# A change to a kernel

A Trainium2 kernel in raw Bass. Each change is traced through the code before it is run; then its result is given, and at the end why.

## The inputs

The reference program's inputs, by name, type and shape:

~~~text
x: float32 [4, 1024, 256]
ctx_1024: float32 [4, 77, 256]
_lenS2: int32 [4]
L0_attn_ln_w: float32 [256]
L0_attn_ln_b: float32 [256]
L0_attn_Wq: float32 [256, 256]
L0_attn_Wk: float32 [256, 256]
L0_attn_Wv: float32 [256, 512]
L0_attn_conv_q: float32 [256, 4]
L0_attn_conv_k: float32 [256, 4]
L0_attn_conv_v: float32 [512, 4]
L0_attn_Wb: float32 [256, 4]
L0_attn_Wa: float32 [256, 4]
L0_attn_A_log: float32 [4]
L0_attn_dt_bias: float32 [4]
L0_attn_Wg: float32 [256, 512]
L0_attn_norm_w: float32 [128]
L0_attn_Wo: float32 [512, 256]
L0_xattn_Wq: float32 [256, 1024]
L0_xattn_Wk: float32 [256, 1024]
L0_xattn_Wv: float32 [256, 1024]
L0_xattn_Wo: float32 [1024, 256]
L0_xattn_q_norm_w: float32 [64]
L0_xattn_k_norm_w: float32 [64]
L0_ffn_router_w: float32 [8, 256]
L0_ffn_gate_w: float32 [8, 256, 512]
L0_ffn_gate_b: float32 [8, 512]
L0_ffn_up_w: float32 [8, 256, 512]
L0_ffn_up_b: float32 [8, 512]
L0_ffn_down_w: float32 [8, 512, 256]
L0_ffn_down_b: float32 [8, 256]
~~~

## The kernel

This version passes the check below. Parts that the changes do not touch are left out, as marked.

~~~python
from contextlib import ExitStack, contextmanager
import numpy as np
import concourse.bass as bass
from concourse import mybir
P = 128
F32 = mybir.dt.float32
I32 = mybir.dt.int32
ALU = mybir.AluOpType
ACT = mybir.ActivationFunctionType
AX_X = mybir.AxisListType.X
BATCH, SEQ, D = 4, 1024, 256
KD = D // P
TILES = BATCH * SEQ // P
BLK = 4
BT = BLK * P
BLOCKS = TILES // BLK
H, HK, HV, TAPS = 4, 64, 128, 4
DK, DV = H * HK, H * HV
QKV = 2 * DK + DV
CHUNKS = SEQ // P
EPS = 1e-5
NORM_EPS = 1e-6
# ... lines 23 to 28 stand in the diff
C_NM0 = 5 * P
C_LEV = 6 * P
LEVELS = 7
C_BLK = C_LEV + (LEVELS - 1) * P // 2
C_LT = C_BLK + 2
# ... lines 34 to 36 left out
C_N = C_LOW + NE * NE
# ... lines 38 to 60 left out
    def sem(name):
        taken.append(nc.alloc_semaphore(name=name))
        return taken[-1]
# ... lines 64 to 66 left out
def project_stage(nc, a, s):
    with ExitStack() as ctx:
        sb = lambda n, shape: ctx.enter_context(nc.sbuf_tensor(n, shape, F32))
        bank = lambda n: ctx.enter_context(nc.psum_tensor(n, [P, 512], F32))
        sem = ctx.enter_context(stage_semaphores(nc))
# ... lines 72 to 76 left out
        con = sb("con1", [P, C_N])
# ... lines 78 to 84 left out
        eps = sb("eps1", [P, 2])
        zeros = sb("zeros1", [P, NCT, TAPS - 1])
        xin = [sb(f"xin{b}", [P, BLK, D]) for b in range(2)]
        stats = sb("stats1", [P, BLK, 6])
        mv = sb("mv1", [P, BLK, 2])
        rstd = sb("rstd1", [P, BLK])
# ... lines 91 to 114 left out
        sd_done = sem("sd_done")
# ... lines 116 to 129 left out
        ss_done = sem("ss_done")
# ... lines 131 to 144 left out
        def _(sp):
            sp.dma_start(con[:], a["consts"]).then_inc(weights_in, 16)
            for k, w in enumerate((a["L0_attn_Wq"], a["L0_attn_Wk"], a["L0_attn_Wv"])):
                lo = (0, DK, 2 * DK)[k]
# ... lines 149 to 154 left out
            for k, w in enumerate((a["L0_attn_conv_q"], a["L0_attn_conv_k"], a["L0_attn_conv_v"])):
                lo, n = (0, DK // P, 2 * DK // P)[k], w.shape[0] // P
# ... lines 157 to 385 left out
def delta_stage(nc, a, s):
    with ExitStack() as ctx:
        sb = lambda n, shape: ctx.enter_context(nc.sbuf_tensor(n, shape, F32))
        bank = lambda n: ctx.enter_context(nc.psum_tensor(n, [P, 512], F32))
        sem = ctx.enter_context(stage_semaphores(nc))
        G = range(BATCH)
        per = lambda n, shape: [sb(f"{n}{b}", shape) for b in G]
        con = sb("con2", [P, C_N])
        w_o = sb("w_o", [P, H, D])
        norm_w = sb("norm_w", [P, 1])
        eps = sb("eps2", [P, 1])
# ... lines 397 to 418 left out
        stats = per("stats2_", [P, 6])
        mv = per("mv2_", [P, 2])
        rstd = per("rstd2_", [P, 1])
        x1t = per("x1t", [P, D])
        X, Qs, Pm, Am, og, ogT = g_gt, E, Em, Eb, bb, u
        A = [bank(f"psA{b}") for b in G]
        B = [bank(f"psB{b}") for b in G]
# ... lines 426 to 444 left out
        ident = con[:, C_ID:C_ID + P]
        rows = lambda slot: slice(HK * (slot // 2), HK * (slot // 2) + HK)
# ... lines 447 to 640 left out
        def _(act):
            act.wait_ge(weights_in, 48)
            act.wait_ge(set_up, 1 + BATCH)
            with act.Fori(0, CHUNKS) as c:
# ... lines 645 to 677 left out
                for b in G:
                    act.wait_ge(o_done, at(b))
                    act.wait_ge(s_done, at(b))
                    for k in range(H):
                        bk = (A, B)[k // 2][b]
                        q = nc.scalar.activation(og[b][:, k, :], bk[:, (k % 2) * P:(k % 2 + 1) * P], ACT.Square,
                                                 accum_out=ssum[b][:, k:k + 1])
# ... lines 685 to 696 left out
        def _(dve):
            dve.wait_ge(weights_in, 48)
            with dve.Fori(0, CHUNKS) as c:
# ... lines 700 to 740 left out
                for b in G:
# ... lines 742 to 745 left out
                    for k in range(H):
                        bk, h = (A, B)[k // 2][b], head(k)
# ... lines 748 to 761 left out
                for b in G:
                    dve.wait_ge(rs_done, at(b))
                    dve.wait_ge(gx_in[b], c * 32 + 32)
                    for k in range(H):
                        bk, h = (A, B)[k // 2][b], head(k)
# ... lines 767 to 782 left out
                for b in G:
                    dve.wait_ge(sd_done, at(b))
                    nc.vector.reciprocal(rstd[b][:], rstd[b][:]).then_inc(r_done, 1)
                for b in G:
                    dve.wait_ge(r_done, at(b))
                    nc.vector.tensor_scalar(x1t[b][:], x1t[b][:], mv[b][:, 0:1], rstd[b][:, 0:1],
                                            ALU.subtract, ALU.mult).then_inc(x1_done, 1)
def context_stage(nc, a, s):
    with ExitStack() as ctx:
        sb = lambda n, shape: ctx.enter_context(nc.sbuf_tensor(n, shape, F32))
        bank = lambda n: ctx.enter_context(nc.psum_tensor(n, [P, 512], F32))
        sem = ctx.enter_context(stage_semaphores(nc))
        XJ = XW // P
        con = sb("con3", [P, C_N])
        w_k = sb("xw_k", [P, KD, XW])
        w_v = sb("xw_v", [P, KD, XW])
        nw = sb("xnw", [P, 2])
        eps = sb("eps3", [P, 1])
        cx = sb("cx", [P, D])
        cxT = sb("cxT", [P, KD, CTX])
        k_sb = sb("k_sb", [P, XW])
# ... lines 804 to 810 stand in the diff
        madd = sb("madd3", [P, CTX])
        ps_c = bank("ps_c")
        ps_k = [bank(f"ps_k{h}") for h in range(2)]
        ps_v = [bank(f"ps_v{h}") for h in range(2)]
        ps_kT = [bank(f"ps_kT{h}") for h in range(2)]
        (weights_in, ctx_in, set_up, nw_done, cxT_done, cxT_sb, k_done, v_done, k_out, sq_done, ss_done, sd_done,
         r_done, rm_done, len_done, valid_done, m_half, madd_done, k_scaled, kT_done, kT_sb, v_sb_done, stored) = [
            sem(f"c_{n}") for n in
            ("weights_in ctx_in set_up nw_done cxT_done cxT_sb k_done v_done k_out sq_done ss_done sd_done r_done "
             "rm_done len_done valid_done m_half madd_done k_scaled kT_done kT_sb v_sb_done stored").split()]
        block = ctx.enter_context(nc.Block())
        ident = con[:, C_ID:C_ID + P]
        @block.sync
        def _(sp):
            sp.dma_start(con[:], a["consts"]).then_inc(weights_in, 16)
# ... lines 826 to 831 left out
            with sp.Fori(0, BATCH) as b:
# ... lines 833 to 835 left out
                sp.dma_start(ctx_len[:], a["_lenS2"].rearrange("(b a) -> b a", a=1)[bass.ds(b, 1), :]
                             .broadcast_to([P, 1])).then_inc(ctx_in, 16)
                sp.wait_ge(kT_sb, 2 * b + 2)
                sp.dma_start(s["kT"][b], kT[:]).then_inc(stored, 16)
                sp.wait_ge(v_sb_done, 2 * b + 2)
                sp.dma_start(s["v"][b], v_sb[0:CTX, :]).then_inc(stored, 16)
                sp.wait_ge(madd_done, b + 1)
                sp.dma_start(s["madd"][b], madd[:]).then_inc(stored, 16)
            sp.wait_ge(stored, 48 * BATCH)
# ... lines 845 to 850 stand in the diff
            with pe.Fori(0, BATCH) as b:
                pe.wait_ge(ctx_in, b * 32 + 32)
                pe.wait_ge(cxT_sb, b)
                for c in range(KD):
                    mm = pe.transpose(ps_c[:, c * P:c * P + CTX], cx[0:CTX, c * P:(c + 1) * P],
                                      con[0:CTX, C_ID:C_ID + CTX])
# ... lines 857 to 871 left out
                pe.wait_ge(kT_sb, 2 * b)
                for j in range(XJ):
                    mm = pe.transpose(ps_kT[j // 4][:, (j % 4) * P:(j % 4) * P + CTX],
                                      k_sb[0:CTX, j * P:(j + 1) * P], con[0:CTX, C_ID:C_ID + CTX])
# ... lines 876 to 882 stand in the diff
                act.wait_ge(v_done, b)
                nc.scalar.activation(cxT[:], ps_c[:, 0:KD * P].rearrange("p (c j) -> p c j", c=KD)[:, :, 0:CTX],
                                     ACT.Copy).then_inc(cxT_sb, 1)
                act.wait_ge(k_done, b + 1)
                act.wait_ge(kT_done, b)
                act.wait_ge(ss_done, b)
                for h in range(2):
                    nc.scalar.activation(k_sb[0:CTX, h * 512:(h + 1) * 512], ps_k[h][0:CTX, :], ACT.Copy
# ... lines 891 to 895 left out
                for h in range(2):
                    nc.scalar.activation(v_sb[0:CTX, h * 512:(h + 1) * 512], ps_v[h][0:CTX, :], ACT.Copy
                                         ).then_inc(v_sb_done, 1)
                act.wait_ge(ss_done, b + 1)
                nc.scalar.activation(ss[0:CTX, :], ss[0:CTX, :], ACT.Sqrt, bias=eps[0:CTX, 0:1], scale=1.0 / XD
# ... lines 901 to 907 stand in the diff
        def _(dve):
            dve.wait_ge(weights_in, 16 * 7)
            nc.vector.tensor_tensor(nw[:, 0:1], nw[:, 0:1], nw[:, 1:2], ALU.mult).then_inc(nw_done, 1)
            with dve.Fori(0, BATCH) as b:
# ... lines 912 to 914 left out
                nc.vector.tensor_tensor(valid[:], con[:, C_COL:C_COL + 1], len_f[:], ALU.is_lt
                                        ).then_inc(valid_done, 1)
                dve.wait_ge(stored, b * 48)
# ... lines 918 to 924 stand in the diff
                                        ALU.add).then_inc(ss_done, 1)
                dve.wait_ge(sd_done, b + 1)
                nc.vector.reciprocal(ss[0:CTX, :], ss[0:CTX, :]).then_inc(r_done, 1)
                dve.wait_ge(r_done, b + 1)
# ... lines 929 to 932 left out
                v = k_sb[0:CTX, :].rearrange("p (h d) -> p h d", d=XD)
                nc.vector.tensor_tensor(v, v, ss[0:CTX, :].unsqueeze(2).broadcast_to([CTX, XH, XD]), ALU.mult
                                        ).then_inc(k_scaled, 1)
def cross_stage(nc, a, s):
    with ExitStack() as ctx:
        sb = lambda n, shape: ctx.enter_context(nc.sbuf_tensor(n, shape, F32))
        bank = lambda n: ctx.enter_context(nc.psum_tensor(n, [P, 512], F32))
        sem = ctx.enter_context(stage_semaphores(nc))
        T = range(BLK)
# ... lines 942 to 956 stand in the diff
        qT = sb("qT", [P, XJ, BT])
        q2 = [sb(f"q2_{k}", [P, BT]) for k in range(2)]
# ... lines 959 to 997 stand in the diff
            sp.dma_start(w_q[:], a["L0_xattn_Wq"].rearrange("(k p) n -> p k n", p=P)).then_inc(weights_in, 16)
            sp.dma_start(w_o[:], a["L0_xattn_Wo"].rearrange("(k p) n -> p k n", p=P)).then_inc(weights_in, 16)
# ... lines 1000 to 1250 stand in the diff
        sem = ctx.enter_context(stage_semaphores(nc))
        con = sb("con5", [P, C_N])
        lg = sb("lg5", [P, TILES, NE])
        pr = sb("pr", [P, TILES, NE])
# ... lines 1255 to 1274 left out
        loaded, steps, shifted, exped, picked, counted, tot_done, placed = [
# ... lines 1276 to 1303 left out
        def _(dve):
# ... lines 1305 to 1309 left out
            V = nc.vector
# ... lines 1311 to 1335 left out
            for e in range(NE):
                sc = V.tensor_tensor_scan(cum[:, e, :], con[:, C_ONE:C_ONE + TILES], tot[:, :, e], 0.0,
# ... lines 1338 to 1381 left out
def expert_stage(nc, a, s):
    with ExitStack() as ctx:
        sb = lambda n, shape, dt=F32: ctx.enter_context(nc.sbuf_tensor(n, shape, dt))
        bank = lambda n: ctx.enter_context(nc.psum_tensor(n, [P, 512], F32))
        sem = ctx.enter_context(stage_semaphores(nc))
# ... lines 1387 to 1390 left out
        ident = sb("ident6", [P, P])
# ... lines 1392 to 1442 left out
            def store(t):
                q, m, j = t
                row = s["ys"][j]
                sp.wait_ge(o_done[q], m + 1)
                sp.dma_start(row, o[q][:]).then_inc(o_out[q], 16)
# ... lines 1448 to 1564 left out
def combine_stage(nc, a, s, out):
    with ExitStack() as ctx:
        sb = lambda n, shape, dt=F32: ctx.enter_context(nc.sbuf_tensor(n, shape, dt))
        sem = ctx.enter_context(stage_semaphores(nc))
# ... lines 1569 to 1571 left out
        x2 = [sb(f"x2_7{q}", [P, D]) for q in r_]
# ... lines 1573 to 1576 left out
        stats = [sb(f"stats7_{q}", [P, 6]) for q in r_]
        mv = [sb(f"mv7_{q}", [P, 2]) for q in r_]
        rstd = [sb(f"rstd7_{q}", [P, 1]) for q in r_]
        eps = sb("eps7", [P, 1])
        set_up, seen, dseen = sem("f_set_up"), sem("f_seen"), sem("f_dseen")
        x_in, y_in, idx_done, wt_done, a_done, b_done, st_done, mv_done, sd_done, r_done, z_done, z_out = [
# ... lines 1583 to 1622 left out
        def _(dve):
            with dve.Fori(0, TILES // R) as i:
# ... lines 1625 to 1638 left out
                for q in r_:
                    dve.wait_ge(b_done[q], i + 1)
                    nc.vector.bn_stats(stats[q][:], x2[q][:]).then_inc(st_done[q], 1)
                for q in r_:
                    dve.wait_ge(st_done[q], i + 1)
                    nc.vector.sem_inc(dseen, 1)
                    nc.vector.bn_aggr(mv[q][:], stats[q][:]).then_inc(mv_done[q], 1)
                for q in r_:
                    dve.wait_ge(sd_done[q], i + 1)
                    nc.vector.reciprocal(rstd[q][:], rstd[q][:]).then_inc(r_done[q], 1)
                for q in r_:
                    dve.wait_ge(r_done[q], i + 1)
                    dve.wait_ge(z_out[q], i * 16)
                    nc.vector.tensor_scalar(z[q][:], x2[q][:], mv[q][:, 0:1], rstd[q][:, 0:1],
                                            ALU.subtract, ALU.mult).then_inc(z_done[q], 1)
def build(nc, a, out, stages=99):
    dram = lambda n, shape: nc.dram_tensor(n, shape, F32, kind="Internal").ap()
    s = {
# ... lines 1657 to 1663 stand in the diff
        "lg": dram("lg", [TILES, P, NE]),
        "xs": dram("xs", [FT + 1, P, D]),
        "ys": dram("ys", [FT, P, D]),
    }
# ... lines 1668 to 1700 left out
~~~

## The check

Each version is built for the chip and then run in the instruction-level simulator with its race detector on. The run must end, and the outputs must be finite and agree with the reference within bounds. A version can fail by a data race, a semaphore race, a deadlock, NaN or inf, wrong values, a read of memory that it has not written, or a refusal by the build. The simulator fills memory that was never written with NaN and refuses most reads of bytes that still belong to an earlier tile.

## Change 1, to the kernel above

~~~diff
--- before.py
+++ after.py
@@ -23,6 +23,7 @@
 DECAY_FLOOR = -200.0
 XH, XD, CTX = 16, 64, 77
 XW = XH * XD
+KC = CTX + CTX % 2
 NE, FF = 8, 512
 FT = (TILES * P * 2) // P + NE - 1
 C_ID, C_LE, C_GT, C_GE, C_ONE = 0, P, 2 * P, 3 * P, 4 * P
@@ -804,7 +805,7 @@
         k_sq = sb("k_sq", [P, XW])
         v_sb = sb("v_sb", [P, XW])
         ss = sb("ss3", [P, XH])
-        kT = sb("kT3", [P, XJ, CTX])
+        kT = sb("kT3", [P, XJ, KC])
         ctx_len = ctx.enter_context(nc.sbuf_tensor("ctx_len", [P, 1], I32))
         len_f = sb("len_f", [P, 1])
         valid = sb("valid", [P, 1])
@@ -845,6 +846,7 @@
         @block.gpsimd
         def _(pool):
             nc.gpsimd.memset(eps[:], EPS).then_inc(set_up, 1)
+            nc.gpsimd.memset(kT[:, :, CTX:KC], 0.0).then_inc(set_up, 1)
         @block.tensor
         def _(pe):
             pe.wait_ge(weights_in, 16 * 7)
@@ -876,7 +878,7 @@
                 mm.then_inc(kT_done, 1)
         @block.scalar
         def _(act):
-            act.wait_ge(set_up, 1)
+            act.wait_ge(set_up, 2)
             act.wait_ge(nw_done, 1)
             with act.Fori(0, BATCH) as b:
                 act.wait_ge(cxT_done, b + 1)
@@ -901,7 +903,7 @@
                                      ).then_inc(sd_done, 1)
                 act.wait_ge(kT_done, b + 1)
                 for h in range(2):
-                    nc.scalar.activation(kT[:, 4 * h:4 * h + 4, :],
+                    nc.scalar.activation(kT[:, 4 * h:4 * h + 4, 0:CTX],
                                          ps_kT[h][:].rearrange("p (c j) -> p c j", c=4)[:, :, 0:CTX],
                                          ACT.Copy, scale=nw[:, 0:1]).then_inc(kT_sb, 1)
         @block.vector
@@ -918,7 +920,7 @@
                 nc.vector.tensor_scalar(madd[:], con[:, C_IOTA:C_IOTA + CTX], len_f[:, 0:1], None, ALU.is_lt
                                         ).then_inc(m_half, 1)
                 dve.wait_ge(m_half, b + 1)
-                nc.vector.tensor_scalar(madd[:], madd[:], -1.0, 1e9, ALU.add, ALU.mult).then_inc(madd_done, 1)
+                nc.vector.tensor_scalar(madd[:], madd[:], -1.0, 1e30, ALU.add, ALU.mult).then_inc(madd_done, 1)
                 dve.wait_ge(sq_done, b + 1)
                 dve.wait_ge(k_scaled, b)
                 nc.vector.tensor_reduce(ss[0:CTX, :], k_sq[0:CTX, :].rearrange("p (h d) -> p h d", d=XD), AX_X,
@@ -942,15 +944,16 @@
         XJ = XW // P
         per = lambda n, shape: [sb(f"{n}{t}", shape) for t in T]
         x1_v = s["x1"].rearrange("(n t) p d -> n p t d", t=BLK)
-        x2_v = s["x2"]
+        x2_v = s["x2"].rearrange("(n t) p d -> n p t d", t=BLK)
+        lg_v = s["lg"].rearrange("(n t) p e -> n p t e", t=BLK)
         con = sb("con4", [P, C_N])
         w_q = sb("xw_q", [P, KD, XW])
         w_o = sb("xw_o", [P, XJ, D])
         w_r = sb("w_r", [P, KD, NE])
         eps = sb("eps4", [P, 2])
         zeros = sb("zeros4", [P, D])
-        x1b = sb("x1b", [P, BLK, D])
-        kT = sb("kT4", [P, XJ, CTX])
+        x1b = [sb(f"x1b{k}", [P, BLK, D]) for k in range(2)]
+        kT = sb("kT4", [P, XJ, KC])
         v = sb("v4", [P, XW])
         madd = sb("madd4", [P, CTX])
         x1T = sb("x1T", [P, KD, BT])
@@ -959,39 +962,56 @@
         rq = sb("rq", [P, BLK, XH])
         sc = per("sc", [P, XH, CTX])
         mx = per("mx", [P, XH])
+        nb = per("nb", [P, XH])
+        den = per("den", [P, XH])
         aT = per("aT", [P, XH, P])
         on = per("on", [P, XW])
-        onT = per("onT", [P, XJ, P])
-        x2t = per("x2t", [P, D])
-        x2T = per("x2T", [P, KD, P])
-        lg = per("lg", [P, NE])
-        stats = per("stats4_", [P, 6])
-        mv = per("mv4_", [P, 2])
-        rstd = per("rstd4_", [P, 1])
+        onT = [aT[t][:, 0:XJ, :] for t in T]
+        x2t = sb("x2t", [P, BLK, D])
+        x2T = sb("x2T", [P, BLK, KD, P])
+        lg = sb("lg4", [P, BLK, NE])
+        stats = sb("stats4", [P, BLK, 6])
+        mv = sb("mv4", [P, BLK, 2])
+        rstd = sb("rstd4", [P, BLK])
         A = [bank(f"xA{t}") for t in T]
         B = [bank(f"xB{t}") for t in T]
-        J, SS = (A[2], A[3]), B[0]
+        J, SS, XT, LG = (A[2], A[3]), B[0], (B[1], B[2]), B[3]
         weights_in = sem("x_weights_in")
-        x1_in = sem("x_x1_in")
+        x1_in = [sem(f"x_x1_in{k}") for k in range(2)]
         kv_in = sem("x_kv_in")
         zero_out = sem("x_zero_out")
+        x2_out = sem("x_x2_out")
+        lg_out = sem("x_lg_out")
         qp_done = [sem(f"x_qp_done{k}") for k in range(2)]
         q_sb = [sem(f"x_q_sb{k}") for k in range(2)]
         q2_done = [sem(f"x_q2_done{k}") for k in range(2)]
         ss_done = [sem(f"x_ss_done{k}") for k in range(2)]
-        x2_out = [sem(f"x_x2_out{t}") for t in T]
         sc_sb = [sem(f"x_sc_sb{t}") for t in T]
         aT_a = [sem(f"x_aT_a{t}") for t in T]
         aT_b = [sem(f"x_aT_b{t}") for t in T]
-        names = ("set_up x1T_done x1T_sb rq_sd rq_done sc_done masked mx_done shifted exp_done sum_done "
+        names = ("set_up x1T_done x1T_sb rq_sd rq_done sc_done mx_done nb_done exp_done "
                  "rs_done aT_done pv_done on_done onT_done onT_a onT_b wo_done y_done st_done st_seen "
                  "mv_done sd_done r_done x2_done x2T_done x2T_sb lg_done lg_sb").split()
-        (set_up, x1T_done, x1T_sb, rq_sd, rq_done, sc_done, masked, mx_done, shifted, exp_done, sum_done,
+        (set_up, x1T_done, x1T_sb, rq_sd, rq_done, sc_done, mx_done, nb_done, exp_done,
          rs_done, aT_done, pv_done, on_done, onT_done, onT_a, onT_b, wo_done, y_done, st_done, st_seen,
          mv_done, sd_done, r_done, x2_done, x2T_done, x2T_sb, lg_done, lg_sb) = [sem(f"x_{n}") for n in names]
         block = ctx.enter_context(nc.Block())
         ident = con[:, C_ID:C_ID + P]
         HX = XJ // 2
+        at_j = XJ // 2
+        lg_j = at_j + 2
+        def blocks(eng, queries, attend, norm):
+            def pair(i, last):
+                attend(i, 0, i * 2)
+                norm(i * 2)
+                queries(i * 2 + 1, 1, i, True)
+                attend(i, 1, i * 2 + 1)
+                norm(i * 2 + 1)
+                queries(i * 2 + 2, 0, i + 1, not last)
+            queries(0, 0, 0, False)
+            with eng.Fori(0, BATCH - 1) as i:
+                pair(i, False)
+            pair(BATCH - 1, True)
         @block.sync
         def _(sp):
             sp.dma_start(con[:], a["consts"]).then_inc(weights_in, 16)
@@ -1000,251 +1020,289 @@
             for c in range(KD):
                 sp.dma_start(w_r[:, c, :], a["L0_ffn_router_w"].rearrange("e (k p) -> p k e", p=P)[:, c, :],
                              allow_slow_non_contiguous=True).then_inc(weights_in, 16)
+            def load_kv(i):
+                sp.dma_start(kT[:], s["kT"][i]).then_inc(kv_in, 16)
+                sp.dma_start(v[0:CTX, :], s["v"][i]).then_inc(kv_in, 16)
+                sp.dma_start(madd[:], s["madd"][i]).then_inc(kv_in, 16)
+            def store(n):
+                sp.wait_ge(x2_done, n * BLK + BLK)
+                sp.dma_start(x2_v[n], x2t[:]).then_inc(x2_out, 16)
+                sp.wait_ge(lg_sb, n + 1)
+                sp.dma_start(lg_v[n], lg[:]).then_inc(lg_out, 16)
+            sp.dma_start(x1b[0][:], x1_v[0]).then_inc(x1_in[0], 16)
+            load_kv(0)
             sp.wait_ge(set_up, 3)
             sp.dma_start(s["xs"].rearrange("t p d -> p t d"), zeros[:].unsqueeze(1).broadcast_to([P, FT + 1, D])
                          ).then_inc(zero_out, 16)
-            with sp.Fori(0, BATCH) as i:
-                for half in range(2):
-                    n = i * 2 + half
-                    sp.wait_ge(y_done, n * BLK)
-                    sp.dma_start(x1b[:], x1_v[n]).then_inc(x1_in, 16)
-                    if half == 0:
-                        sp.wait_ge(pv_done, n * BLK)
-                        sp.wait_ge(masked, n * BLK)
-                        sp.dma_start(kT[:], s["kT"][i]).then_inc(kv_in, 16)
-                        sp.dma_start(v[0:CTX, :], s["v"][i]).then_inc(kv_in, 16)
-                        sp.dma_start(madd[:], s["madd"][i]).then_inc(kv_in, 16)
+            def pair(i, last):
+                n = i * 2
+                sp.wait_ge(y_done, n * BLK)
+                sp.dma_start(x1b[1][:], x1_v[n + 1]).then_inc(x1_in[1], 16)
+                store(n)
+                if not last:
+                    sp.wait_ge(y_done, n * BLK + BLK)
+                    sp.dma_start(x1b[0][:], x1_v[n + 2]).then_inc(x1_in[0], 16)
+                    sp.wait_ge(pv_done, n * BLK + 2 * BLK)
+                    load_kv(i + 1)
+                store(n + 1)
+            with sp.Fori(0, BATCH - 1) as i:
+                pair(i, False)
+            pair(BATCH - 1, True)
             sp.wait_ge(zero_out, 16)
+            sp.wait_ge(x2_out, 16 * BLOCKS)
+            sp.wait_ge(lg_out, 16 * BLOCKS)
         @block.gpsimd
         def _(pool):
             nc.gpsimd.memset(eps[:, 0:1], EPS).then_inc(set_up, 1)
             nc.gpsimd.memset(eps[:, 1:2], XD * EPS).then_inc(set_up, 1)
             nc.gpsimd.memset(zeros[:], 0.0).then_inc(set_up, 1)
-            with pool.Fori(0, BATCH) as i:
-                for half in range(2):
-                    n = i * 2 + half
-                    at = lambda t: n * BLK + t + 1
-                    for j in range(XJ):
-                        pool.wait_ge(q_sb[j % 2], n * HX + j // 2 + 1)
-                        pool.wait_ge(ss_done[j % 2], n * HX + j // 2)
-                        nc.gpsimd.tensor_tensor(q2[j % 2][:], qT[:, j, :], qT[:, j, :], ALU.mult
-                                                ).then_inc(q2_done[j % 2], 1)
-                    pool.wait_ge(kv_in, i * 48 + 48)
-                    for t in T:
-                        pool.wait_ge(sc_sb[t], n * 2 + 2)
-                        nc.gpsimd.tensor_tensor(sc[t][:], sc[t][:], madd[:].unsqueeze(1).broadcast_to([P, XH, CTX]),
-                                                ALU.add).then_inc(masked, 1)
-                    for t in T:
-                        pool.wait_ge(mx_done, at(t))
-                        nc.gpsimd.tensor_tensor(sc[t][:], sc[t][:], mx[t][:].unsqueeze(2).broadcast_to([P, XH, CTX]),
-                                                ALU.subtract).then_inc(shifted, 1)
-                    for t in T:
-                        pool.wait_ge(x2_done, at(t))
-                        pool.dma_start(x2_v[n * BLK + t], x2t[t][:]).then_inc(x2_out[t], 16)
-                    for t in T:
-                        pool.wait_ge(lg_sb, at(t))
-                        pool.dma_start(s["lg"][n * BLK + t], lg[t][:]).then_inc(x2_out[t], 16)
-            for t in T:
-                pool.wait_ge(x2_out[t], 32 * BLOCKS)
+            with pool.Fori(0, BLOCKS) as m:
+                for j in range(XJ):
+                    pool.wait_ge(q_sb[j % 2], m * HX + j // 2 + 1)
+                    pool.wait_ge(ss_done[j % 2], m * HX + j // 2)
+                    nc.gpsimd.tensor_tensor(q2[j % 2][:], qT[:, j, :], qT[:, j, :], ALU.mult
+                                            ).then_inc(q2_done[j % 2], 1)
         @block.tensor
         def _(pe):
             pe.wait_ge(weights_in, 16 * 5)
-            with pe.Fori(0, BATCH) as i:
-                for half in range(2):
-                    n = i * 2 + half
-                    at = lambda t: n * BLK + t + 1
-                    pe.wait_ge(x1_in, n * 16 + 16)
-                    pe.wait_ge(lg_sb, n * BLK)
-                    pe.wait_ge(x2T_sb, n * BLK)
+            def x2_turned(n):
+                pe.wait_ge(x2_done, n * BLK + BLK)
+                for t in T:
                     for c in range(KD):
-                        for t in T:
-                            mm = pe.transpose(A[c][:, t * P:(t + 1) * P], x1b[:, t, c * P:(c + 1) * P], ident)
-                    mm.then_inc(x1T_done, 1)
-                    pe.wait_ge(x1T_sb, n * KD + KD)
-                    def sums(j):
-                        pe.wait_ge(q2_done[j % 2], n * HX + j // 2 + 1)
-                        for t in T:
-                            mm = pe.matmul(SS[:, t * XH + 2 * j:t * XH + 2 * j + 2], q2[j % 2][:, t * P:(t + 1) * P],
-                                           con[:, C_BLK:C_BLK + 2], start=True, stop=True)
-                        mm.then_inc(ss_done[j % 2], 1)
-                    for j in range(XJ):
-                        pe.wait_ge(q_sb[j % 2], n * HX + j // 2)
-                        for c in range(KD):
-                            mm = pe.matmul(J[j % 2][:], w_q[:, c, j * P:(j + 1) * P], x1T[:, c, :],
-                                           start=c == 0, stop=c == KD - 1)
-                        mm.then_inc(qp_done[j % 2], 1)
-                        if j >= 2:
-                            sums(j - 2)
-                    for j in (XJ - 2, XJ - 1):
-                        sums(j)
-                    pe.wait_ge(kv_in, i * 48 + 48)
-                    pe.wait_ge(q_sb[1], n * HX + HX)
-                    pe.wait_ge(rq_sd, n + 1)
+                        lo = (t % 2) * D + c * P
+                        mm = pe.transpose(XT[t // 2][:, lo:lo + P], x2t[:, t, c * P:(c + 1) * P], ident)
+                mm.then_inc(x2T_done, 1)
+            def logits(n):
+                pe.wait_ge(x2T_sb, n * 2 + 2)
+                for t in T:
+                    for c in range(KD):
+                        mm = pe.matmul(LG[:, t * NE:(t + 1) * NE], x2T[:, t, c, :], w_r[:, c, :], start=c == 0,
+                                       stop=c == KD - 1)
+                mm.then_inc(lg_done, 1)
+            def queries(m, b, use, tail):
+                first, after_last = isinstance(m, int) and m == 0, isinstance(m, int) and m == BLOCKS
+                if after_last:
+                    x2_turned(m - 1)
+                    logits(m - 1)
+                    return
+                pe.wait_ge(x1_in[b], use * 16 + 16)
+                if not first:
+                    pe.wait_ge(y_done, m * BLK)
+                for c in range(KD):
+                    for t in T:
+                        mm = pe.transpose(A[c][:, t * P:(t + 1) * P], x1b[b][:, t, c * P:(c + 1) * P], ident)
+                mm.then_inc(x1T_done, 1)
+                pe.wait_ge(x1T_sb, m * KD + KD)
+                def sums(j):
+                    pe.wait_ge(q2_done[j % 2], m * HX + j // 2 + 1)
+                    for t in T:
+                        slots = SS[:, t * XH + 8 * (j // 4):t * XH + 8 * (j // 4) + 8].rearrange("p (r a) -> p r a", r=2)
+                        mm = pe.matmul(slots[:, :, j % 4], q2[j % 2][:, t * P:(t + 1) * P],
+                                       con[:, C_BLK:C_BLK + 2], start=True, stop=True)
+                    mm.then_inc(ss_done[j % 2], 1)
+                for j in range(XJ):
+                    if not (first and j < 2):
+                        pe.wait_ge(q_sb[j % 2], m * HX + j // 2)
+                    for c in range(KD):
+                        mm = pe.matmul(J[j % 2][:], w_q[:, c, j * P:(j + 1) * P], x1T[:, c, :],
+                                       start=c == 0, stop=c == KD - 1)
+                    mm.then_inc(qp_done[j % 2], 1)
+                    if j >= 2:
+                        sums(j - 2)
+                    if tail and j == at_j:
+                        x2_turned(m - 1)
+                    if tail and j == lg_j:
+                        logits(m - 1)
+                for j in (XJ - 2, XJ - 1):
+                    sums(j)
+            def attend(i, half, n):
+                at = lambda t: n * BLK + t + 1
+                pe.wait_ge(kv_in, i * 48 + 48)
+                pe.wait_ge(q_sb[1], n * HX + HX)
+                pe.wait_ge(rq_sd, n + 1)
+                pe.wait_ge(lg_sb, n)
+                for g in range(2):
+                    for t in T:
+                        if g:
+                            pe.wait_ge(sc_sb[t], n * 2 + 1)
+                        for tt in range(4):
+                            for r, bk in enumerate((A[t], B[t])):
+                                rows = slice(r * XD, (r + 1) * XD)
+                                mm = pe.matmul(bk[:, tt * KC:(tt + 1) * KC],
+                                               qT[rows, 4 * g + tt, t * P:(t + 1) * P],
+                                               kT[rows, 4 * g + tt, :], start=True, stop=True)
+                        mm.then_inc(sc_done, 1)
+                for g in range(2):
+                    for t in T:
+                        if g:
+                            pe.wait_ge(aT_a[t], n * 2 + 1)
+                            pe.wait_ge(aT_b[t], n * 2 + 1)
+                        else:
+                            pe.wait_ge(exp_done, at(t))
+                        for k in range(8):
+                            bk = (A, B)[k // 4][t]
+                            mm = pe.transpose(bk[0:CTX, (k % 4) * P:(k % 4 + 1) * P], sc[t][:, 8 * g + k, :],
+                                              ident)
+                        mm.then_inc(aT_done, 1)
+                for t in T:
+                    pe.wait_ge(aT_a[t], n * 2 + 2)
+                    pe.wait_ge(aT_b[t], n * 2 + 2)
                     for g in range(2):
-                        for t in T:
-                            if g:
-                                pe.wait_ge(sc_sb[t], n * 2 + 1)
-                            for tt in range(4):
-                                for r, bk in enumerate((A[t], B[t])):
-                                    rows = slice(r * XD, (r + 1) * XD)
-                                    mm = pe.matmul(bk[:, tt * CTX:(tt + 1) * CTX],
-                                                   qT[rows, 4 * g + tt, t * P:(t + 1) * P],
-                                                   kT[rows, 4 * g + tt, :], start=True, stop=True)
-                            mm.then_inc(sc_done, 1)
-                    for g in range(2):
-                        for t in T:
-                            if g:
-                                pe.wait_ge(aT_a[t], n * 2 + 1)
-                                pe.wait_ge(aT_b[t], n * 2 + 1)
-                            else:
-                                pe.wait_ge(exp_done, at(t))
-                            for k in range(8):
-                                bk = (A, B)[k // 4][t]
-                                mm = pe.transpose(bk[0:CTX, (k % 4) * P:(k % 4 + 1) * P], sc[t][:, 8 * g + k, :],
-                                                  ident)
-                            mm.then_inc(aT_done, 1)
-                    for t in T:
-                        pe.wait_ge(aT_a[t], n * 2 + 2)
-                        pe.wait_ge(aT_b[t], n * 2 + 2)
-                        for g in range(2):
-                            for tt in range(4):
-                                for r in range(2):
-                                    h = 8 * g + 2 * tt + r
-                                    mm = pe.matmul((A, B)[g][t][:, (2 * tt + r) * XD:(2 * tt + r + 1) * XD],
-                                                   aT[t][0:CTX, 8 * g + 4 * r + tt, :], v[0:CTX, h * XD:(h + 1) * XD],
-                                                   start=True, stop=True)
-                        mm.then_inc(pv_done, 1)
-                    for t in T:
-                        pe.wait_ge(on_done, at(t))
-                        for k in range(XJ):
-                            bk = (A, B)[k // 4][t]
-                            mm = pe.transpose(bk[:, (k % 4) * P:(k % 4 + 1) * P], on[t][:, k * P:(k + 1) * P], ident)
-                        mm.then_inc(onT_done, 1)
-                    for t in T:
-                        pe.wait_ge(onT_a, at(t))
-                        pe.wait_ge(onT_b, at(t))
-                        for k in range(XJ):
-                            mm = pe.matmul(A[t][:, 0:D], onT[t][:, k, :], w_o[:, k, :], start=k == 0,
-                                           stop=k == XJ - 1)
-                        mm.then_inc(wo_done, 1)
-                    for t in T:
-                        pe.wait_ge(x2_done, at(t))
-                        for c in range(KD):
-                            mm = pe.transpose(B[t][:, c * P:(c + 1) * P], x2t[t][:, c * P:(c + 1) * P], ident)
-                        mm.then_inc(x2T_done, 1)
-                    for t in T:
-                        pe.wait_ge(x2T_sb, at(t))
-                        for c in range(KD):
-                            mm = pe.matmul(A[t][:, 0:NE], x2T[t][:, c, :], w_r[:, c, :], start=c == 0,
-                                           stop=c == KD - 1)
-                        mm.then_inc(lg_done, 1)
+                        for tt in range(4):
+                            for r in range(2):
+                                h = 8 * g + 2 * tt + r
+                                mm = pe.matmul((A, B)[g][t][:, (2 * tt + r) * XD:(2 * tt + r + 1) * XD],
+                                               aT[t][0:CTX, 8 * g + 4 * r + tt, :], v[0:CTX, h * XD:(h + 1) * XD],
+                                               start=True, stop=True)
+                    mm.then_inc(pv_done, 1)
+                for t in T:
+                    pe.wait_ge(on_done, at(t))
+                    for k in range(XJ):
+                        bk = (A, B)[k // 4][t]
+                        mm = pe.transpose(bk[:, (k % 4) * P:(k % 4 + 1) * P], on[t][:, k * P:(k + 1) * P], ident)
+                    mm.then_inc(onT_done, 1)
+                for t in T:
+                    pe.wait_ge(onT_a, at(t))
+                    pe.wait_ge(onT_b, at(t))
+                    for k in range(XJ):
+                        mm = pe.matmul(A[t][:, 0:D], onT[t][:, k, :], w_o[:, k, :], start=k == 0,
+                                       stop=k == XJ - 1)
+                    mm.then_inc(wo_done, 1)
+            blocks(pe, queries, attend, lambda n: None)
         @block.scalar
         def _(act):
             act.wait_ge(set_up, 3)
-            with act.Fori(0, BATCH) as i:
-                for half in range(2):
-                    n = i * 2 + half
-                    at = lambda t: n * BLK + t + 1
-                    act.wait_ge(x1T_done, n + 1)
+            def queries(m, b, use, tail):
+                after_last = isinstance(m, int) and m == BLOCKS
+                def x2_out_of_psum(n):
+                    act.wait_ge(x2T_done, n + 1)
+                    for k in range(2):
+                        nc.scalar.activation(x2T[:, 2 * k:2 * k + 2], XT[k][:].rearrange("p (t c j) -> p t c j", c=KD,
+                                                                                        j=P),
+                                             ACT.Copy).then_inc(x2T_sb, 1)
+                if not after_last:
+                    act.wait_ge(x1T_done, m + 1)
                     for c in range(KD):
                         nc.scalar.activation(x1T[:, c, :], A[c][:], ACT.Copy).then_inc(x1T_sb, 1)
-                    for j in range(XJ):
-                        act.wait_ge(qp_done[j % 2], n * HX + j // 2 + 1)
-                        nc.scalar.activation(qT[:, j, :], J[j % 2][:], ACT.Copy).then_inc(q_sb[j % 2], 1)
-                    act.wait_ge(ss_done[0], n * HX + HX)
-                    act.wait_ge(ss_done[1], n * HX + HX)
-                    act.wait_ge(sc_sb[BLK - 1], n * 2)
-                    nc.scalar.activation(rq[:], SS[:, 0:BLK * XH].rearrange("p (t h) -> p t h", t=BLK), ACT.Sqrt,
-                                         bias=eps[:, 1:2]).then_inc(rq_sd, 1)
-                    for t in T:
-                        act.wait_ge(shifted, at(t))
-                        nc.scalar.activation(sc[t][:], sc[t][:], ACT.Exp).then_inc(exp_done, 1)
-                    for g in range(2):
-                        for t in T:
-                            act.wait_ge(aT_done, n * BLK * 2 + g * BLK + t + 1)
-                            nc.scalar.activation(aT[t][0:CTX, 8 * g:8 * g + 4, :],
-                                                 A[t][0:CTX, :].rearrange("p (k j) -> p k j", k=4), ACT.Copy
-                                                 ).then_inc(aT_a[t], 1)
-                    for t in T:
-                        act.wait_ge(onT_done, at(t))
-                        nc.scalar.activation(onT[t][:, 0:4, :], A[t][:].rearrange("p (k j) -> p k j", k=4), ACT.Copy
-                                             ).then_inc(onT_a, 1)
-                    for t in T:
-                        act.wait_ge(mv_done, at(t))
-                        nc.scalar.activation(rstd[t][:], mv[t][:, 1:2], ACT.Sqrt, bias=eps[:, 0:1]
-                                             ).then_inc(sd_done, 1)
-                    for t in T:
-                        act.wait_ge(x2T_done, at(t))
-                        nc.scalar.activation(x2T[t][:], B[t][:, 0:D].rearrange("p (c j) -> p c j", c=KD), ACT.Copy
-                                             ).then_inc(x2T_sb, 1)
+                if tail or after_last:
+                    act.wait_ge(mv_done, m * BLK)
+                    nc.scalar.activation(rstd[:], mv[:, :, 1], ACT.Sqrt, bias=eps[:, 0:1]).then_inc(sd_done, 1)
+                if after_last:
+                    x2_out_of_psum(m - 1)
+                    return
+                for j in range(XJ):
+                    act.wait_ge(qp_done[j % 2], m * HX + j // 2 + 1)
+                    nc.scalar.activation(qT[:, j, :], J[j % 2][:], ACT.Copy).then_inc(q_sb[j % 2], 1)
+                    if tail and j == at_j:
+                        x2_out_of_psum(m - 1)
+                act.wait_ge(ss_done[0], m * HX + HX)
+                act.wait_ge(ss_done[1], m * HX + HX)
+                nc.scalar.activation(rq[:], SS[:, 0:BLK * XH].rearrange("p (t h) -> p t h", t=BLK), ACT.Sqrt,
+                                     bias=eps[:, 1:2]).then_inc(rq_sd, 1)
+            def attend(i, half, n):
+                at = lambda t: n * BLK + t + 1
+                def weights(t):
+                    act.wait_ge(nb_done, at(t))
+                    for k in range(XH):
+                        e = nc.scalar.activation(sc[t][:, k, :], sc[t][:, k, :], ACT.Exp, bias=nb[t][:, k:k + 1],
+                                                 scale=rq[:, t, k:k + 1], accum_out=den[t][:, k:k + 1])
+                    e.then_inc(exp_done, 1)
+                def out_of_psum(g, t):
+                    act.wait_ge(aT_done, n * BLK * 2 + g * BLK + t + 1)
+                    nc.scalar.activation(aT[t][0:CTX, 8 * g:8 * g + 4, :],
+                                         A[t][0:CTX, :].rearrange("p (k j) -> p k j", k=4), ACT.Copy
+                                         ).then_inc(aT_a[t], 1)
+                weights(0)
+                for t in range(1, BLK):
+                    weights(t)
+                    out_of_psum(0, t - 1)
+                out_of_psum(0, BLK - 1)
+                for t in T:
+                    out_of_psum(1, t)
+                for t in T:
+                    act.wait_ge(onT_done, at(t))
+                    nc.scalar.activation(onT[t][:, 0:4, :], A[t][:].rearrange("p (k j) -> p k j", k=4), ACT.Copy
+                                         ).then_inc(onT_a, 1)
+            blocks(act, queries, attend, lambda n: None)
         @block.vector
         def _(dve):
-            with dve.Fori(0, BATCH) as i:
-                for half in range(2):
-                    n = i * 2 + half
-                    at = lambda t: n * BLK + t + 1
-                    dve.wait_ge(rq_sd, n + 1)
-                    nc.vector.reciprocal(rq[:], rq[:]).then_inc(rq_done, 1)
-                    dve.wait_ge(rq_done, n + 1)
-                    for g in range(2):
-                        for t in T:
-                            dve.wait_ge(sc_done, n * BLK * 2 + g * BLK + t + 1)
-                            for r, bk in enumerate((A[t], B[t])):
-                                q = rq[:, t, 8 * g:8 * g + 8].rearrange("p (a r) -> p r a", r=2)[:, r, :]
-                                m = nc.vector.tensor_tensor(sc[t][:, 8 * g + 4 * r:8 * g + 4 * r + 4, :],
-                                                            bk[:, 0:4 * CTX].rearrange("p (a c) -> p a c", c=CTX),
-                                                            q.unsqueeze(2).broadcast_to([P, 4, CTX]), ALU.mult)
-                            m.then_inc(sc_sb[t], 1)
+            def queries(m, b, use, tail):
+                after_last = isinstance(m, int) and m == BLOCKS
+                if tail or after_last:
+                    if not (isinstance(m, int) and m == 1):
+                        dve.wait_ge(lg_out, m * 16 - 16)
+                    dve.wait_ge(lg_done, m)
+                    nc.vector.tensor_copy(lg[:], LG[:, 0:BLK * NE].rearrange("p (t e) -> p t e", e=NE)
+                                          ).then_inc(lg_sb, 1)
+                if after_last:
+                    return
+                dve.wait_ge(rq_sd, m + 1)
+                nc.vector.reciprocal(rq[:], rq[:]).then_inc(rq_done, 1)
+            def attend(i, half, n):
+                at = lambda t: n * BLK + t + 1
+                dve.wait_ge(rq_done, n + 1)
+                dve.wait_ge(kv_in, i * 48 + 48)
+                for g in range(2):
                     for t in T:
-                        dve.wait_ge(masked, at(t))
-                        nc.vector.tensor_reduce(mx[t][:], sc[t][:], AX_X, ALU.max).then_inc(mx_done, 1)
+                        dve.wait_ge(sc_done, n * BLK * 2 + g * BLK + t + 1)
+                        for r, bk in enumerate((A[t], B[t])):
+                            m = nc.vector.tensor_tensor(sc[t][:, 8 * g + 4 * r:8 * g + 4 * r + 4, :],
+                                                        bk[:, 0:4 * KC].rearrange("p (a c) -> p a c",
+                                                                                 c=KC)[:, :, 0:CTX],
+                                                        madd[:].unsqueeze(1).broadcast_to([P, 4, CTX]), ALU.add)
+                        m.then_inc(sc_sb[t], 1)
+                        if g:
+                            dve.wait_ge(sc_sb[t], n * 2 + 2)
+                            nc.vector.tensor_reduce(mx[t][:], sc[t][:], AX_X, ALU.max).then_inc(mx_done, 1)
+                            dve.wait_ge(mx_done, at(t))
+                            nc.vector.scalar_tensor_tensor(nb[t][:], mx[t][:], -1.0, rq[:, t, :],
+                                                           ALU.mult, ALU.mult).then_inc(nb_done, 1)
+                for g in range(2):
                     for t in T:
-                        dve.wait_ge(exp_done, at(t))
-                        nc.vector.tensor_reduce(mx[t][:], sc[t][:], AX_X, ALU.add).then_inc(sum_done, 1)
-                    for t in T:
-                        dve.wait_ge(sum_done, at(t))
-                        nc.vector.reciprocal(mx[t][:], mx[t][:]).then_inc(rs_done, 1)
-                    for g in range(2):
-                        for t in T:
-                            dve.wait_ge(aT_done, n * BLK * 2 + g * BLK + t + 1)
-                            nc.vector.tensor_copy(aT[t][0:CTX, 8 * g + 4:8 * g + 8, :],
-                                                  B[t][0:CTX, :].rearrange("p (k j) -> p k j", k=4)
-                                                  ).then_inc(aT_b[t], 1)
-                    for t in T:
-                        dve.wait_ge(pv_done, at(t))
-                        dve.wait_ge(rs_done, at(t))
-                        for g, bk in enumerate((A[t], B[t])):
-                            w = mx[t][:, 8 * g:8 * g + 8].rearrange("p (r a) -> p a r", r=2)
-                            m = nc.vector.tensor_tensor(
-                                on[t][:, g * 512:(g + 1) * 512].rearrange("p (a r d) -> p a r d", r=2, d=XD),
-                                bk[:].rearrange("p (a r d) -> p a r d", r=2, d=XD),
-                                w.unsqueeze(3).broadcast_to([P, 4, 2, XD]), ALU.mult)
-                        m.then_inc(on_done, 1)
-                    for t in T:
-                        dve.wait_ge(onT_done, at(t))
-                        nc.vector.tensor_copy(onT[t][:, 4:8, :], B[t][:].rearrange("p (k j) -> p k j", k=4)
-                                              ).then_inc(onT_b, 1)
-                    for t in T:
-                        dve.wait_ge(wo_done, at(t))
-                        dve.wait_ge(x2_out[t], n * 32)
-                        nc.vector.tensor_tensor(x2t[t][:], x1b[:, t, :], A[t][:, 0:D], ALU.add).then_inc(y_done, 1)
-                    for t in T:
-                        dve.wait_ge(y_done, at(t))
-                        nc.vector.bn_stats(stats[t][:], x2t[t][:]).then_inc(st_done, 1)
-                    for t in T:
-                        dve.wait_ge(st_done, at(t))
-                        nc.vector.sem_inc(st_seen, 1)
-                        nc.vector.bn_aggr(mv[t][:], stats[t][:]).then_inc(mv_done, 1)
-                    for t in T:
-                        dve.wait_ge(sd_done, at(t))
-                        nc.vector.reciprocal(rstd[t][:], rstd[t][:]).then_inc(r_done, 1)
-                    for t in T:
-                        dve.wait_ge(r_done, at(t))
-                        nc.vector.tensor_scalar(x2t[t][:], x2t[t][:], mv[t][:, 0:1], rstd[t][:, 0:1],
-                                                ALU.subtract, ALU.mult).then_inc(x2_done, 1)
-                    for t in T:
-                        dve.wait_ge(lg_done, at(t))
-                        nc.vector.tensor_copy(lg[t][:], A[t][:, 0:NE]).then_inc(lg_sb, 1)
+                        dve.wait_ge(aT_done, n * BLK * 2 + g * BLK + t + 1)
+                        nc.vector.tensor_copy(aT[t][0:CTX, 8 * g + 4:8 * g + 8, :],
+                                              B[t][0:CTX, :].rearrange("p (k j) -> p k j", k=4)
+                                              ).then_inc(aT_b[t], 1)
+                for t in T:
+                    dve.wait_ge(exp_done, at(t))
+                    nc.vector.reciprocal(den[t][:], den[t][:]).then_inc(rs_done, 1)
+                for t in T:
+                    dve.wait_ge(pv_done, at(t))
+                    dve.wait_ge(rs_done, at(t))
+                    for g, bk in enumerate((A[t], B[t])):
+                        w = den[t][:, 8 * g:8 * g + 8].rearrange("p (r a) -> p a r", r=2)
+                        m = nc.vector.tensor_tensor(
+                            on[t][:, g * 512:(g + 1) * 512].rearrange("p (a r d) -> p a r d", r=2, d=XD),
+                            bk[:].rearrange("p (a r d) -> p a r d", r=2, d=XD),
+                            w.unsqueeze(3).broadcast_to([P, 4, 2, XD]), ALU.mult)
+                    m.then_inc(on_done, 1)
+                for t in T:
+                    dve.wait_ge(onT_done, at(t))
+                    nc.vector.tensor_copy(onT[t][:, 4:8, :], B[t][:].rearrange("p (k j) -> p k j", k=4)
+                                          ).then_inc(onT_b, 1)
+                dve.wait_ge(x2_out, n * 16)
+                dve.wait_ge(x2T_done, n)
+                for t in T:
+                    dve.wait_ge(wo_done, at(t))
+                    nc.vector.tensor_tensor(x2t[:, t, :], x1b[half][:, t, :], A[t][:, 0:D], ALU.add
+                                            ).then_inc(y_done, 1)
+            def norm(n):
+                at = lambda t: n * BLK + t + 1
+                for t in T:
+                    dve.wait_ge(y_done, at(t))
+                    nc.vector.bn_stats(stats[:, t, :], x2t[:, t, :]).then_inc(st_done, 1)
+                dve.wait_ge(st_done, at(BLK - 1))
+                dve.wait_ge(sd_done, n)
+                nc.vector.sem_inc(st_seen, 1)
+                for t in T:
+                    nc.vector.bn_aggr(mv[:, t, :], stats[:, t, :]).then_inc(mv_done, 1)
+                dve.wait_ge(sd_done, n + 1)
+                nc.vector.reciprocal(rstd[:], rstd[:]).then_inc(r_done, 1)
+                dve.wait_ge(r_done, n + 1)
+                for t in T:
+                    nc.vector.tensor_scalar(x2t[:, t, :], x2t[:, t, :], mv[:, t, 0:1], rstd[:, t:t + 1],
+                                            ALU.subtract, ALU.mult).then_inc(x2_done, 1)
+            blocks(dve, queries, attend, norm)
 def route_stage(nc, a, s):
     with ExitStack() as ctx:
         sb = lambda n, shape, dt=F32: ctx.enter_context(nc.sbuf_tensor(n, shape, dt))
@@ -1657,7 +1715,7 @@
         "qkvg": dram("qkvg", [TILES, P, QKV + DV]),
         "gb": dram("gb", [TILES, P, 2 * H]),
         "x1": dram("x1", [TILES, P, D]),
-        "kT": dram("kT", [BATCH, P, XW // P, CTX]),
+        "kT": dram("kT", [BATCH, P, XW // P, KC]),
         "v": dram("v", [BATCH, CTX, XW]),
         "madd": dram("madd", [BATCH, P, CTX]),
         "x2": dram("x2", [TILES, P, D]),
~~~

### Trace

1. Hunks in order.
- `KC = CTX + CTX % 2` is 78.
- Context stage: `kT` becomes [P, 8, 78]; the pool memsets column 77 and `set_up` reaches 2; ACT writes `0:CTX`; the mask constant goes from 1e9 to 1e30.
- Cross stage buffers: `x1b` doubled, new `nb` and `den`, `onT` aliased onto `aT`, and `x2t`, `x2T`, `lg`, `stats`, `mv`, `rstd` merged per block. XT is banks B[1] and B[2]; LG is B[3].
- Semaphores: `x1_in` becomes two, `x2_out` is now single, `lg_out` and `nb_done` are new; `masked`, `shifted` and `sum_done` go.
- `blocks` interleaves the norm tail of block n with the queries of n+1. SP takes the stores; the pool's loop keeps only the squares. DRAM `kT` gains a column.

2. Padding. Is column 77 defined before it is stored? The memset increments `set_up`, `act.wait_ge(set_up, 2)` precedes any ACT write, and SP stores `kT` after `kT_sb`. The memset is therefore ordered ahead of the store, and ACT never overwrites that column. Scores span 4*78 = 312 fp32, inside a 512-column bank, and DVE reads `[:, :, 0:CTX]`.

3. Names and space. The string and the tuple both run `set_up … nb_done exp_done rs_done … lg_sb`, 28 each. Space: `aT` is 32 KiB, `sc` about 19.3, `qT` and `on` 16 each, the weights 16, and the extra `x1b` adds 4 while the old `onT` gave back 16. Growth is negative.

4. Start. `queries(0,0,0,False)`: PE waits `x1_in[0]` 16, which SP issues before the loop, then transposes into A[0] and A[1]. ACT copies, giving `x1T_sb` 2. For j = 0 and 1 the J waits are skipped; j = 2 waits `q_sb[0]` 1. The pool squares after `q_sb`, and PE `sums` waits `q2_done`. ACT takes the root after `ss_done` reaches 4 on each, and DVE inverts.

5. Slot order. Head 2j+r goes to SS slot 8*(j//4)+4r+j%4 by `slots[:, :, j % 4]`. The score slot is 8g+4r+tt with j = 4g+tt. They agree, so `rq[:, t, k:k+1]` matches `sc[t][:, k, :]`. `den` read as `(r a) -> p a r` puts head 2a+r back in place. Each SS matmul is a complete start/stop group; the Trainium skill's PSUM page says a first matmul clears bits, not data, so neighbouring columns survive.

6. Softmax arithmetic. DVE forms s + madd, the max, then nb = -mx*rq; ACT computes exp(rq*s + nb), with the sum in `den`. rq is positive and at most 1/sqrt(64e-5), about 39.5, so masked inputs reach about -4e31: finite, with exp 0. Does a fully masked row break? There a fused multiply-add could leave a huge rounding remainder, but it needs a context length of 0. The input lengths are not printed; with one valid key the maximum is an ordinary number and `den` is about 1 or more.

7. Could the interleaving deadlock at block 0 to 1? DVE `norm(0)` gives `mv_done` 4 and waits `sd_done` 1. ACT in `queries(1)` first needs `x1T_done` 2; PE needs `x1_in[1]` 16, loaded after `y_done` >= 0, and `y_done` 4, given before the norm. ACT then takes the root, DVE finishes, and `x2_done` is 4. PE at j = 4 runs `sums(2)`, then `x2_turned(0)`; ACT after copying j = 4 waits `x2T_done` 1. PE j = 6 needs `q_sb[0]` of j = 4, already given; `logits(0)` needs `x2T_sb` 2. DVE takes `lg_done` 1 and proceeds to `rq_sd` 2. No cycle.

8. SP order, middle trip i = 1, n = 2: `y_done` 8, load x1b[1], `store(2)` (`x2_done` 12, `lg_sb` 3), `y_done` 12, load x1b[0] for block 4, `pv_done` 16, `load_kv(2)`, `store(3)`. `lg_sb` 3 comes in `queries(3)`, which needs the x1b[1] load already issued. `lg_sb` 4 comes in `queries(4)`, which needs x1b[0], issued earlier. DVE at m = 4 waits `lg_out` 48, that is stores 0 to 2. All issued in time.

9. Last pair, i = 3: `queries(8, …)` is an int equal to BLOCKS. PE turns block 7; ACT waits `mv_done` 32 and gives `sd_done` 8, which DVE `norm(7)` awaits; DVE waits `lg_out` 112, seven stores, with `store(6)` already past. SP ends on `x2_out` 128 and `lg_out` 128.

10. Banks. B[1], B[2] and B[3] were last read by DVE into `onT`; PE waited `onT_b` for every t. XT is read by ACT and closed by `x2T_sb`; LG by `pe.wait_ge(lg_sb, n)` before scores. SS is closed by `rq_sd`. A[0..3] are read by the residual add, closed by `pe.wait_ge(y_done, m * BLK)`. ACT reads of A[2] and A[3] close through `q_sb[1]`, and j = 6 through the pool and `sums(6)`. Overlaps inside queries use distinct banks: PE in A[3] and B[0] while ACT drains B[1] and B[2].

11. The alias. Is `aT` slot 0..7 still needed when `onT` is written? ACT and DVE write after `onT_done` at(t), which PE gives after the attention-value matmuls that read `aT[t]`. TensorE matmuls complete in program order by the TensorE page. The next block's `aT` copies follow `aT_done`, after the `w_o` matmuls. Rows 77 and up are written by `onT` before they are read.

12. Removed waits. ACT's `sc_sb` wait before writing `rq` is gone: DVE's reads of `rq` precede `nb_done`, which ACT awaited in the earlier attend. `masked` guarded `madd`; DVE now reads it before `sc_sb`, whose chain nb, exp, `pv_done` precedes `load_kv`. `sum_done` disappears with its reduction.

13. Merged buffers. `x2t` rewrite waits `x2_out` n*16 and `x2T_done` n, covering the DMA and PE reads. The latter follows `x2_done`, so the old `rstd` and `mv` reads are finished too, before ACT's next root. `bn_aggr` over `mv` waits `sd_done` n. `lg` is guarded by `lg_out`. Each store of one counter waits through DVE for the preceding one, so increments of two stores do not mix; the three kv loads are awaited at the full 48.

14. Operands. The score add has one PSUM input, ACT scale and bias are [P,1] SBUF pointers, and the pool touches only SBUF. `accum_out` per head has the same form as the delta stage's Square.

15. No printed line yields a fault. The riskiest access is the write of `onT` over `aT`, closed by the `onT_done` waits. Residual risk lies in the unseen context lengths and unusual access forms. A pass is the forecast.

Verdict before the run: it passes the check (chance of passing: 84 in 100).

### Result

The version passed the check.

## Why change 1 passed

A near version failed with a semaphore race:

~~~text
SemaphoreRace: PE (I-3571) waits for semaphore $101 x_x1_in >= 16, which can be met by SP (I-3429) (incremented it to 16) and also by SP (I-3451) (incremented it to 32): on hardware the wait may pass after either.
~~~

From that version to this one (the hunks that bear on the fault; 2 others are left out):

~~~diff
--- before.py
+++ after.py
@@ -978,5 +978,5 @@
         J, SS, XT, LG = (A[2], A[3]), B[0], (B[1], B[2]), B[3]
         weights_in = sem("x_weights_in")
-        x1_in = sem("x_x1_in")
+        x1_in = [sem(f"x_x1_in{k}") for k in range(2)]
         kv_in = sem("x_kv_in")
         zero_out = sem("x_zero_out")
@@ -1005,9 +1005,9 @@
                 attend(i, 0, i * 2)
                 norm(i * 2)
-                queries(i * 2 + 1, 1, True)
+                queries(i * 2 + 1, 1, i, True)
                 attend(i, 1, i * 2 + 1)
                 norm(i * 2 + 1)
-                queries(i * 2 + 2, 0, not last)
-            queries(0, 0, False)
+                queries(i * 2 + 2, 0, i + 1, not last)
+            queries(0, 0, 0, False)
             with eng.Fori(0, BATCH - 1) as i:
                 pair(i, False)
@@ -1030,5 +1030,5 @@
                 sp.wait_ge(lg_sb, n + 1)
                 sp.dma_start(lg_v[n], lg[:]).then_inc(lg_out, 16)
-            sp.dma_start(x1b[0][:], x1_v[0]).then_inc(x1_in, 16)
+            sp.dma_start(x1b[0][:], x1_v[0]).then_inc(x1_in[0], 16)
             load_kv(0)
             sp.wait_ge(set_up, 3)
@@ -1038,9 +1038,9 @@
                 n = i * 2
                 sp.wait_ge(y_done, n * BLK)
-                sp.dma_start(x1b[1][:], x1_v[n + 1]).then_inc(x1_in, 16)
+                sp.dma_start(x1b[1][:], x1_v[n + 1]).then_inc(x1_in[1], 16)
                 store(n)
                 if not last:
                     sp.wait_ge(y_done, n * BLK + BLK)
-                    sp.dma_start(x1b[0][:], x1_v[n + 2]).then_inc(x1_in, 16)
+                    sp.dma_start(x1b[0][:], x1_v[n + 2]).then_inc(x1_in[0], 16)
                     sp.wait_ge(pv_done, n * BLK + 2 * BLK)
                     load_kv(i + 1)
@@ -1080,5 +1080,5 @@
                                        stop=c == KD - 1)
                 mm.then_inc(lg_done, 1)
-            def queries(m, b, tail):
+            def queries(m, b, use, tail):
                 first, after_last = isinstance(m, int) and m == 0, isinstance(m, int) and m == BLOCKS
                 if after_last:
@@ -1086,5 +1086,5 @@
                     logits(m - 1)
                     return
-                pe.wait_ge(x1_in, m * 16 + 16)
+                pe.wait_ge(x1_in[b], use * 16 + 16)
                 if not first:
                     pe.wait_ge(y_done, m * BLK)
~~~

The easiest place to break was the new prefetch of `x1b`. SP issues `x1_v[0]` before its loop. The first load in `pair` waits only for `y_done >= 0`, so the load of block 1 can be in flight beside that of block 0.

With one `x1_in`, PE's first wait for 16 could be met by either load. The near version's message says this of SP I-3429 and I-3451, likely those two loads. The DMA skill page gives the rule: an increment of 16 arrives piecemeal, and two DMAs in flight on one semaphore can fill each other's count, so it advises one semaphore per in-flight slot.

Here `x1_in` has one semaphore per buffer, and PE waits `pe.wait_ge(x1_in[b], use * 16 + 16)`. Loads on one semaphore are separated: the load of block 2 waits `y_done` 4, and that of block 3 waits `y_done` 8. Those adds follow `wo_done`, hence PE's earlier wait on that semaphore. The count `use` fits: block 2 is use 1 of buffer 0 and waits for 32.

The kernel before the change had one `x1b` and one `x1_in`, but each load waited `y_done` for the whole previous block, so two were never in flight.

On a chip. No chip run of this version is shown, and a pass in the simulator leaves that open.

The trace in hindsight. The forecast was right. Steps 7 to 9 decided it: their block 0, middle and last counts come out as stated, and no cycle appears.

The sharpest risk was not tested. Step 4 only used `x1_in[0]` 16, and step 13 checked mixing of increments for `x2_out`, `lg_out` and the kv loads but left out `x1_in`. Step 15 named the `onT` alias as riskiest, which its `onT_done` waits do close.

The pass settles step 6's doubt about context lengths only for the inputs run, and step 14's operand forms for the build and simulator. The unprinted lengths were that step's open point.

To carry over. When a change double-buffers a load so that the next DMA can be issued before the previous one is awaited, check that each load a wait does not count is ordered after that wait or after the increments that it counts, for which one semaphore per buffer is a simple way; recount the wait values per buffer.
